# A change to a kernel

A Trainium2 kernel in Tile for eight cores. Each change is traced through the code before it is run; then its result is given, and at the end why.

## The inputs

From the reference program:

~~~python
kernel_name = 'mk_adaln_d1_jaxref_r8_bed3bb'
_drawn_inputs = setup_float32
def setup_float32(seed: int=0):
    np.random.seed(seed)
    _w = jnp.asarray
    def _L0_attn_setup():
        import math
        import jax, jax.numpy as jnp
        import numpy as np
        B, S, D, H = (2, 256, 128, 16)
        HD = D // H
        key = jax.random.key(0)
        k1, k2, k3 = jax.random.split(key, 3)
        h = jax.random.normal(k1, (B, S, D), dtype=jnp.float32)
        Wqvk = jax.random.normal(k2, (D, 3 * D), dtype=jnp.float32) * (1.0 / math.sqrt(D))
        Wo = jax.random.normal(k3, (D, D), dtype=jnp.float32) * (1.0 / math.sqrt(D))
        return {'h': h, 'Wqvk': Wqvk, 'Wo': Wo}
    _L0_attn_in = _L0_attn_setup()
    def _L0_ffn_setup():
        import jax, jax.numpy as jnp
        import numpy as np
        B, S, D = (2, 256, 128)
        E, H, K = (8, 704, 2)
        N_RESERVED = 4
        key = jax.random.key(0)
        ks = jax.random.split(key, 5)
        scale = 0.02
        x = jax.random.normal(ks[0], (B, S, D), dtype=jnp.float32)
        gate_w = jax.random.normal(ks[1], (E, D), dtype=jnp.float32) * scale
        w1 = jax.random.normal(ks[2], (E, D, H), dtype=jnp.float32) * scale
        w3 = jax.random.normal(ks[3], (E, D, H), dtype=jnp.float32) * scale
        w2 = jax.random.normal(ks[4], (E, H, D), dtype=jnp.float32) * scale
        return {'x': x, 'gate_w': gate_w, 'w1': w1, 'w2': w2, 'w3': w3}
    _L0_ffn_in = _L0_ffn_setup()
    _L0_c = _w((lambda *s: np.random.randn(*s).astype(np.float32) * 0.05)(8, 128))
    _L0_wmod = _w((lambda *s: np.random.randn(*s).astype(np.float32) * 0.05)(128, 6 * 128) * 128 ** (-0.5))
    _d = {'L0_attn_h': _L0_attn_in['h'], 'L0_attn_Wqvk': _L0_attn_in['Wqvk'], 'L0_attn_Wo': _L0_attn_in['Wo'], 'L0_ffn_gate_w': _L0_ffn_in['gate_w'], 'L0_ffn_w1': _L0_ffn_in['w1'], 'L0_ffn_w2': _L0_ffn_in['w2'], 'L0_ffn_w3': _L0_ffn_in['w3'], 'L0_c': _L0_c, 'L0_wmod': _L0_wmod}
    _x0 = _d['L0_attn_h']
    _d['L0_attn_h'] = jax.random.normal(jax.random.fold_in(jax.random.key(0), 1), (8, 256, 128), dtype=_x0.dtype)
    del _x0
    return _d
def setup_float32(seed=0):
    import zlib
    import numpy as np
    out = dict(_drawn_inputs(seed))
    spreads = {}
    factors = {'L0_ffn_gate_w': 8.0, 'L0_ffn_w1': 8.0, 'L0_ffn_w2': 8.0, 'L0_ffn_w3': 8.0}
    for name, (base, spread) in spreads.items():
        noise = np.random.default_rng([zlib.crc32(name.encode()), seed]).standard_normal(out[name].shape)
        drawn = base * np.exp(spread * noise) if base else spread * noise
        out[name] = jnp.asarray(drawn.astype(out[name].dtype))
    for name, factor in factors.items():
        out[name] = (out[name] * factor).astype(out[name].dtype)
    return out
def setup_inputs():
    return {k: jnp.asarray(v).astype(jnp.bfloat16) for k, v in setup_float32(0).items()}
~~~

## The kernel

This version passes the check below.

~~~python
from contextlib import ExitStack
import numpy as np
from concourse import mybir, bass
CORES = ("core_a", "core_b", "hbm")
BF = mybir.dt.bfloat16
F32 = mybir.dt.float32
ALU = mybir.AluOpType
ACTF = mybir.ActivationFunctionType
X = mybir.AxisListType.X
E, H, NCH = 4, 704, 22
SCALE = 128.0 ** -0.5
def input_shard_spec():
    return {"L0_attn_h": (CORES, None, None), "L0_c": (CORES, None)}
def bc(ap, axis, n):
    ap = ap.unsqueeze(axis)
    shape = list(ap.shape)
    shape[axis] = n
    return ap.to_broadcast(shape)
def kernel(tc, ins, outs):
    nc = tc.nc
    out = outs[0]
    x, Wqvk, Wo = ins["L0_attn_h"], ins["L0_attn_Wqvk"], ins["L0_attn_Wo"]
    gw, w1, w2, w3 = ins["L0_ffn_gate_w"], ins["L0_ffn_w1"], ins["L0_ffn_w2"], ins["L0_ffn_w3"]
    c, wmod = ins["L0_c"], ins["L0_wmod"]
    V, S, G, T = nc.vector, nc.scalar, nc.gpsimd, nc.tensor
    with tc.sbuf_pool(name="sb", bufs=1) as sb, tc.psum_pool(name="ps", bufs=1) as ps, ExitStack() as ctx:
        _n = [0]
        ps2 = [None]
        ctx1 = ctx.enter_context(ExitStack())
        ctx2 = ctx.enter_context(ExitStack())
        def t_(shape, dt=BF, name=None):
            return sb.tile(shape, dt, name=name)
        def tmp(shape, dt=F32):
            _n[0] += 1
            return sb.tile(shape, dt, name=f"tmp{_n[0]}")
        def p_(tag, shape, dt=F32, pool=None):
            _n[0] += 1
            pool = ps if tag in ("sA", "sB") else ps2[0]
            if pool is None:
                pool = ps2[0] = ctx2.enter_context(tc.psum_pool(name="ps2", bufs=1))
            return pool.tile(shape, dt, name=f"ps{_n[0]}", tag=tag, bufs=1)
        xs = t_([128, 2, 128], BF, "xs")
        ccol = t_([128, 1], BF, "ccol")
        wm = t_([128, 768], BF, "wm")
        wq = t_([128, 384], BF, "wq")
        wo = t_([128, 128], BF, "wo")
        gwb = t_([128, 4], BF, "gwb")
        w1s = t_([128, E, H], BF, "w1s")
        w3s = t_([128, E, H], BF, "w3s")
        w2s = t_([128, NCH, 128], BF, "w2s")
        every = [t_([128, 8, 128], BF, f"every{i}") for i in range(2)]
        idb = t_([128, 128], BF, "idb")
        idf = tmp([128, 128])
        msk = t_([128, 128], BF, "msk")
        wqm = t_([128, 4, 128], BF, "wqm")
        vaug = t_([128, 2, 16, 9], BF, "vaug")
        half = tmp([128, 1])
        w2g = t_([128, NCH + 2, 128], BF, "w2g")
        w1f = w1s[:].rearrange("p e h -> p (e h)")
        w3f = w3s[:].rearrange("p e h -> p (e h)")
        ET = mybir.EngineType
        with tc.manual_schedule(engines={ET.PE, ET.DVE, ET.Activation, ET.Pool, ET.SP}), \
                tc.collective(replica_groups=[list(range(8))], shared_outs=[every[0][:], every[1][:]], sems=2) as cc:
            nc.sync.dma_start(out=xs[:], in_=x[0].rearrange("(t p) d -> p t d", p=128))
            nc.scalar.dma_start(out=ccol[:], in_=c.rearrange("o d -> d o"))
            nc.sync.dma_start(out=wm[:], in_=wmod[:, :])
            nc.sync.dma_start(out=wq[:], in_=Wqvk[:, :])
            nc.sync.dma_start(out=w1s[:], in_=w1[0:4].rearrange("e d h -> d e h"))
            nc.sync.dma_start(out=w3s[:], in_=w3[0:4].rearrange("e d h -> d e h"))
            nc.sync.dma_start(out=wo[:], in_=Wo[:, :])
            nc.sync.dma_start(out=gwb[:], in_=gw[0:4, :].rearrange("e d -> d e"))
            w2v = w2[0:4].rearrange("e h d -> (e h) d").rearrange("(c p) d -> p c d", p=128)
            nc.sync.dma_start(out=w2s[:, 0:11, :], in_=w2v[:, 0:11, :])
            nc.sync.dma_start(out=w2s[:, 11:22, :], in_=w2v[:, 11:22, :])
            S.preload_act_table_set("exp_and_others")
            zt = t_([128, 512], BF, "zt")
            V.memset(zt[:], 0.0)
            V.memset(idb[:], 1.0)
            V.memset(msk[:], 0.0)
            V.memset(half[:], -0.5)
            sts = [tmp([128, 9]) for _ in range(4)]
            for st in sts:
                V.memset(st[:, 6:8], 0.0)
                V.memset(st[:, 8:9], 128 * 1e-5)
            for e in range(E):
                V.memset(w2g[0:64, 6 * e, :] if e % 2 else w2g[64:128, 6 * e + 5, :], 0.0)
            V.memset(wqm[:], 0.0)
            V.memset(vaug[:, :, :, 8:9], 1.0)
            G.affine_select(idb[:], idb[:], [[1, 128]], ALU.is_equal, 0.0, base=0, channel_multiplier=-1)
            G.affine_select(msk[:], msk[:], [[1, 128]], ALU.is_ge, -1.0e30, base=0, channel_multiplier=-1)
            G.tensor_copy(idf[:], idb[:])
            def ln_stats(k, src):
                mv, rs = tmp([128, 2]), tmp([128, 1])
                V.bn_stats(sts[k][:, 0:6], src)
                V.bn_aggr(mv[:], sts[k][:])
                G.tensor_tensor(rs[:], mv[:, 1:2], half[:], ALU.pow)
                return mv, rs
            def premask(s_p):
                for gg in range(2):
                    T.matmul(s_p[:, gg, :], lhsT=idb[:], rhs=bc(msk[:], 1, 4), start=True, stop=False)
            def warm(ap, n=1):
                for _ in range(n):
                    T.matmul(ap, lhsT=zt[:, 0:128], rhs=zt[:], start=True, stop=True)
            sA, sB = p_("sA", [128, 2, 512]), p_("sB", [128, 2, 512])
            warm(sA[:, 0, :], 3)
            premask(sA)
            premask(sB)
            ps1 = ctx1.enter_context(tc.psum_pool(name="ps1", bufs=1))
            def b_(k, shape, dt=F32):
                _n[0] += 1
                return ps1.tile(shape, dt, name=f"b{_n[0]}", tag=f"b{k}", bufs=1)
            ln1 = [None, None]
            ln1[0] = ln_stats(0, xs[:, 0, :])
            th, sc = tmp([128, 1]), tmp([128, 1])
            S.activation(th[:], ccol[:], ACTF.Tanh, scale=0.5)
            V.scalar_tensor_tensor(sc[:], th[:], 1.0, ccol[:], ALU.add, ALU.mult)
            s3 = t_([128, 3], BF, "s3")
            r1, r2 = tmp([128, 1]), tmp([128, 1])
            st1, mv1, rs1 = sts[1], tmp([128, 2]), tmp([128, 1])
            V.bn_stats(st1[:, 0:6], xs[:, 1, :])
            V.tensor_copy(s3[:, 0:1], sc[:])
            V.bn_aggr(mv1[:], st1[:])
            V.tensor_tensor(r1[:], sc[:], s3[:, 0:1], ALU.subtract)
            G.tensor_tensor(rs1[:], mv1[:, 1:2], half[:], ALU.pow)
            ln1[1] = (mv1, rs1)
            mcol_p = b_(1, [128, 4])
            wrm = b_(4, [128, 512])
            for k, j in enumerate((1, 4, 0, 3)):
                T.matmul(mcol_p[:, k:k + 1], lhsT=wm[:, j * 128:(j + 1) * 128], rhs=s3[:, 0:1], start=True, stop=True)
            for j in range(4):
                S.copy(wqm[:].rearrange("p j (g jj e) -> p j g jj e", g=4, jj=4)[:, j, :, j, :],
                       wq[:, 0:128].rearrange("p (g jj e) -> p g jj e", g=4, jj=4)[:, :, j, :])
            mcol = tmp([128, 4])
            CA, CB, SA, SB = (mcol[:, k:k + 1] for k in range(4))
            hT, kT, qm, xns, hps = [], [], [], [], []
            for i in range(2):
                xns.append(t_([128, 128], BF, f"xn{i}"))
                hps.append(b_(2 + i, [128, 128], BF))
                hT.append(t_([128, 128], BF, f"hT{i}"))
                qm.append(t_([128, 4, 128], BF, f"qm{i}"))
                kT.append(t_([128, 128], BF, f"kT{i}"))
            def xnorm(i):
                mv, rs = ln1[i]
                V.tensor_scalar(xns[i][:], xs[:, i, :], mv[:, 0:1], rs[:], ALU.subtract, ALU.mult)
                T.transpose(hps[i][:], xns[i][:], idb[:])
            warm(wrm[:], 1)
            xnorm(0)
            warm(wrm[:], 1)
            V.tensor_scalar(mcol[:, 0:2], mcol_p[:, 0:2], 0.5, 1.0, ALU.mult, ALU.add)
            V.tensor_scalar(mcol[:, 2:4], mcol_p[:, 2:4], 0.5, None, ALU.mult)
            V.tensor_copy(s3[:, 1:2], r1[:])
            xnorm(1)
            V.tensor_tensor(r2[:], r1[:], s3[:, 1:2], ALU.subtract)
            V.tensor_scalar(hT[0][:], hps[0][:], CA, SA, ALU.mult, ALU.add)
            S.activation(hT[1][:], hps[1][:], ACTF.Identity, scale=CA, bias=SA)
            V.tensor_copy(s3[:, 2:3], r2[:])
            k0 = b_(1, [128, 128])
            T.matmul(k0[:], lhsT=wq[:, 256:384], rhs=hT[0][:], start=True, stop=True)
            qa = b_(2, [128, 256])
            for j in range(2):
                T.matmul(qa[:, j * 128:(j + 1) * 128], lhsT=wqm[:, j, :], rhs=hT[0][:], start=True, stop=True)
            qb = b_(3, [128, 256])
            for j in range(2):
                T.matmul(qb[:, j * 128:(j + 1) * 128], lhsT=wqm[:, j + 2, :], rhs=hT[0][:], start=True, stop=True)
            k1 = b_(1, [128, 128])
            T.matmul(k1[:], lhsT=wq[:, 256:384], rhs=hT[1][:], start=True, stop=True)
            v0 = b_(4, [128, 128])
            T.matmul(v0[:], lhsT=hT[0][:], rhs=wq[:, 128:256], start=True, stop=True)
            S.copy(kT[0][:], k0[:])
            V.tensor_copy(qm[0][:, 0:2, :].rearrange("p j s -> p (j s)"), qa[:])
            S.copy(qm[0][:, 2:4, :].rearrange("p j s -> p (j s)"), qb[:])
            q1 = b_(2, [128, 512])
            for j in range(4):
                T.matmul(q1[:, j * 128:(j + 1) * 128], lhsT=wqm[:, j, :], rhs=hT[1][:], start=True, stop=True)
            V.tensor_copy(kT[1][:], k1[:])
            V.tensor_copy(qm[1][:].rearrange("p j s -> p (j s)"), q1[:])
            V.tensor_copy(vaug[:, 0, :, 0:8], v0[:].rearrange("p (h e) -> p h e", e=8))
            P = {}
            def score_mm(s_p, i, tt, gp, masked):
                for gg in range(2):
                    g = 2 * gp + gg
                    T.matmul(s_p[:, gg, :], lhsT=kT[tt][32 * g:32 * g + 32, :],
                             rhs=qm[i][32 * g:32 * g + 32].rearrange("p j s -> p (j s)"), start=not masked, stop=True)
            def expo(s_p, i, tt, gp):
                pt = t_([128, 8, 128], BF, f"P{i}{tt}{gp}")
                S.activation(pt[:].rearrange("p h s -> p (h s)"), s_p[:].rearrange("p a b -> p (a b)"), ACTF.Exp, scale=SCALE)
                P[(i, tt, gp)] = pt
            def av(o_p, i, gp):
                tts = [0] if i == 0 else [1, 0]
                for k in range(8):
                    h = 8 * gp + k
                    for n, tt in enumerate(tts):
                        T.matmul(o_p[:, h, :], lhsT=P[(i, tt, gp)][:, k, :], rhs=vaug[:, tt, h, :],
                                 start=(n == 0), stop=(n == len(tts) - 1))
            rds, flags = {}, {}
            ons, oTs, x2, lns, xn2s, h2, h2f, cws = {}, {}, {}, {}, {}, {}, {}, {}
            def normalize(i, o_p):
                on = t_([128, 16, 8], BF, f"on{i}")
                rd = tmp([128, 16])
                V.reciprocal(rd[:], o_p[:, :, 8])
                rds[i] = rd
                V.tensor_tensor(on[:], o_p[:, :, 0:8], bc(rd[:], 2, 8), ALU.mult)
                ons[i] = on
            def mid_t(i):
                oT_p = p_("m", [128, 128], BF)
                T.transpose(oT_p[:], ons[i][:].rearrange("p h e -> p (h e)"), idb[:])
                oT = t_([128, 128], BF, f"oT{i}")
                V.tensor_copy(oT[:], oT_p[:])
                oTs[i] = oT
            def mid_wo(i):
                wo_p = p_("m", [128, 128])
                T.matmul(wo_p[:], lhsT=oTs[i][:], rhs=wog[:], start=True, stop=True)
                x2[i] = tmp([128, 128])
                V.tensor_tensor(x2[i][:], wo_p[:], xs[:, i, :], ALU.add)
            def mid_ln(i):
                lns[i] = ln_stats(2 + i, x2[i][:])
            def mid_xn(i):
                mv, rs = lns[i]
                xn2s[i] = tmp([128, 128])
                V.tensor_scalar(xn2s[i][:], x2[i][:], mv[:, 0:1], rs[:], ALU.subtract, ALU.mult)
            def mid_h(i):
                hp = p_("m", [128, 128])
                T.transpose(hp[:], xn2s[i][:], idf[:])
                h2[i] = t_([128, 128], BF, f"h2{i}")
                V.tensor_scalar(h2[i][:], hp[:], CB, SB, ALU.mult, ALU.add)
                h2f[i] = tmp([128, 128])
                S.activation(h2f[i][:], hp[:], ACTF.Identity, scale=CB, bias=SB)
            gst = {}
            def gate(i, stage):
                if stage == 0:
                    lg_p = p_("m", [128, 4])
                    T.matmul(lg_p[:], lhsT=h2f[i][:], rhs=gwT[:], start=True, stop=True)
                    lg = lgs[i]
                    V.tensor_copy(lg[:, 0:4], lg_p[:])
                    gst[i] = [tmp([128, 8]), tmp([128, 1]), tmp([128, 4]), tmp([128, 4]), tmp([128, 4])]
                    cws[i] = tmp([128, 4])
                    return
                m8, hs, dl, th_, mk = gst[i]
                lg = lgs[i]
                if stage == 1:
                    V.max(m8[:], lg[:])
                elif stage == 2:
                    V.tensor_tensor(hs[:], m8[:, 0:1], m8[:, 1:2], ALU.add)
                    V.tensor_scalar(mk[:], lg[:, 0:4], m8[:, 1:2], 0.5, ALU.is_ge, ALU.mult)
                elif stage == 5:
                    S.activation(th_[:], dl[:], ACTF.Tanh, scale=0.5)
                elif stage == 3:
                    V.scalar_tensor_tensor(dl[:], lg[:, 0:4], 2.0, hs[:].to_broadcast([128, 4]), ALU.mult, ALU.subtract)
                elif stage == 4:
                    V.scalar_tensor_tensor(cws[i][:], th_[:], 1.0, mk[:], ALU.add, ALU.mult)
            def check(i):
                rd, top, ne, bad = rds[i], tmp([128, 16]), tmp([128, 16]), tmp([128, 1])
                V.tensor_scalar(top[:], rd[:], 1.0e30, None, ALU.min)
                V.scalar_tensor_tensor(ne[:], rd[:], 1.0e-30, top[:], ALU.max, ALU.not_equal, accum_out=bad[:])
                cnt = p_("m", [1, 1])
                T.matmul(cnt[:], lhsT=bad[:], rhs=onef[:], start=True, stop=True)
                fi = t_([1, 1], mybir.dt.int32, f"flag{i}")
                V.tensor_scalar(fi[:], cnt[:], 0.5, None, ALU.is_gt)
                flags[i] = fi
            def exact(i):
                T_, nh = 128 * (i + 1), 4 // (i + 1)
                oall = tmp([128, 16, 9])
                S.preload_act_table_set("exp_and_others")
                for h0 in range(0, 16, nh):
                    g = h0 // 4
                    s_p = p_("o", [128, nh, T_])
                    for k in range(nh):
                        j = (h0 + k) % 4
                        for tt in range(i + 1):
                            dst = s_p[:, k, tt * 128:(tt + 1) * 128]
                            if tt == i:
                                T.matmul(dst, lhsT=msk[:], rhs=idb[:], start=True, stop=False)
                            T.matmul(dst, lhsT=qm[i][32 * g:32 * g + 32, j, :], rhs=kT[tt][32 * g:32 * g + 32, :],
                                     start=tt != i, stop=True)
                    nm = sb.tile([128, nh], F32, name=f"nm{i}{h0}", tag=f"nm{i}", bufs=1)
                    V.tensor_reduce(nm[:], s_p[:], axis=X, op=ALU.max, negate=True)
                    V.tensor_scalar(nm[:], nm[:], SCALE, None, ALU.mult)
                    pn = sb.tile([128, nh, T_], BF, name=f"pn{i}{h0}", tag=f"pn{i}", bufs=1)
                    for k in range(nh):
                        S.activation(pn[:, k, :], s_p[:, k, :], ACTF.Exp, bias=nm[:, k:k + 1], scale=SCALE)
                    pT_p = p_("m", [128, nh, T_], BF)
                    for k in range(nh):
                        for tt in range(i + 1):
                            T.transpose(pT_p[:, k, tt * 128:(tt + 1) * 128], pn[:, k, tt * 128:(tt + 1) * 128], idb[:])
                    pT = sb.tile([128, nh, T_], BF, name=f"pT{i}{h0}", tag=f"pT{i}", bufs=1)
                    V.tensor_copy(pT[:], pT_p[:])
                    ov = p_("m", [128, nh, 9])
                    for k in range(nh):
                        for tt in range(i + 1):
                            T.matmul(ov[:, k, :], lhsT=pT[:, k, tt * 128:(tt + 1) * 128], rhs=vaug[:, tt, h0 + k, :],
                                     start=tt == 0, stop=tt == i)
                    V.tensor_copy(oall[:, h0:h0 + nh, :], ov[:])
                S.preload_act_table_set("silu_and_others")
                rd = tmp([128, 16])
                V.reciprocal(rd[:], oall[:, :, 8])
                on = t_([128, 16, 8], BF, f"onx{i}")
                V.tensor_tensor(on[:], oall[:, :, 0:8], bc(rd[:], 2, 8), ALU.mult)
                oT_p = p_("m", [128, 128], BF)
                T.transpose(oT_p[:], on[:].rearrange("p h e -> p (h e)"), idb[:])
                oT = t_([128, 128], BF, f"oTx{i}")
                V.tensor_copy(oT[:], oT_p[:])
                wo_p = p_("m", [128, 128])
                T.matmul(wo_p[:], lhsT=oT[:], rhs=wog[:], start=True, stop=True)
                x2x = tmp([128, 128])
                V.tensor_tensor(x2x[:], wo_p[:], xs[:, i, :], ALU.add)
                mv, rs = ln_stats(2 + i, x2x[:])
                xn = tmp([128, 128])
                V.tensor_scalar(xn[:], x2x[:], mv[:, 0:1], rs[:], ALU.subtract, ALU.mult)
                hp = p_("m", [128, 128])
                T.transpose(hp[:], xn[:], idf[:])
                hb, hf = t_([128, 128], BF, f"h2x{i}"), tmp([128, 128])
                V.tensor_scalar(hb[:], hp[:], CB, SB, ALU.mult, ALU.add)
                V.tensor_scalar(hf[:], hp[:], CB, SB, ALU.mult, ALU.add)
                lg_p = p_("m", [128, 4])
                T.matmul(lg_p[:], lhsT=hf[:], rhs=gwT[:], start=True, stop=True)
                lg, m8, hs, dl, th_, mk, cw = lgs[i], tmp([128, 8]), tmp([128, 1]), tmp([128, 4]), tmp([128, 4]), tmp([128, 4]), tmp([128, 4])
                V.tensor_copy(lg[:, 0:4], lg_p[:])
                V.max(m8[:], lg[:])
                V.tensor_tensor(hs[:], m8[:, 0:1], m8[:, 1:2], ALU.add)
                V.tensor_scalar(mk[:], lg[:, 0:4], m8[:, 1:2], 0.5, ALU.is_ge, ALU.mult)
                V.scalar_tensor_tensor(dl[:], lg[:, 0:4], 2.0, hs[:].to_broadcast([128, 4]), ALU.mult, ALU.subtract)
                S.activation(th_[:], dl[:], ACTF.Tanh, scale=0.5)
                V.scalar_tensor_tensor(cw[:], th_[:], 1.0, mk[:], ALU.add, ALU.mult)
                y = None
                for q in range(0, NCH, 2):
                    ab_p = p_("o", [128, 2, 256])
                    for wsel, wf in enumerate((w1f, w3f)):
                        for k in range(2):
                            T.matmul(ab_p[:, wsel, k * 128:(k + 1) * 128], lhsT=wf[:, (q + k) * 128:(q + k + 1) * 128], rhs=hb[:],
                                     start=True, stop=True)
                    sl = sb.tile([128, 256], BF, name=f"slx{i}{q}", tag=f"slx{i}", bufs=1)
                    hh = sb.tile([128, 2, 128], BF, name=f"hhx{i}{q}", tag=f"hhx{i}", bufs=1)
                    S.activation(sl[:], ab_p[:, 0, :], ACTF.Silu)
                    V.tensor_tensor(hh[:].rearrange("p a b -> p (a b)"), sl[:], ab_p[:, 1, :], ALU.mult)
                    for k in range(2):
                        for sl_ in SLOTS[q + k]:
                            e = sl_ // 6
                            if sl_ % 6 == 0:
                                y = p_("m", [128, 128])
                            T.matmul(y[:], lhsT=hh[:, k, :], rhs=w2g[:, sl_, :], start=(sl_ % 6 == 0), stop=(sl_ % 6 == 5))
                            if sl_ % 6 == 5:
                                V.scalar_tensor_tensor(acc[i][:] if e == 3 else x2x[:], y[:], cw[:, e:e + 1], x2x[:], ALU.mult, ALU.add)
            def guard(i):
                fl = nc.values_load(flags[i][0:1, 0:1], engines=[ET.PE, ET.DVE, ET.Activation, ET.Pool], min_val=0, max_val=1)
                with tc.If(fl == 1):
                    exact(i)
            def w2scale(es):
                for e in es:
                    c0, odd = (11 * e + 1) // 2, e % 2
                    if odd:
                        G.tensor_tensor(w2g[64:128, 6 * e, :], w2s[64:128, c0 - 1, :], gB[64:128, 1, :], ALU.mult)
                    G.tensor_tensor(w2g[:, 6 * e + odd:6 * e + odd + 5, :], w2s[:, c0:c0 + 5, :], bc(gB[:, 1, :], 1, 5), ALU.mult)
                    if not odd:
                        G.tensor_tensor(w2g[0:64, 6 * e + 5, :], w2s[0:64, c0 + 5, :], gB[0:64, 1, :], ALU.mult)
            SLOTS = {}
            for ch in range(NCH):
                SLOTS[ch] = [ch] if ch < 5 else [5, 6] if ch == 5 else [ch + 1] if ch < 16 else [17, 18] if ch == 16 else [ch + 2]
            GR = [list(range(q0, min(q0 + 4, NCH))) for q0 in range(0, NCH, 4)]
            abp, hhs, acc, ypt = {}, {}, {}, {}
            YB = {0: "ooom", 1: "omom"}
            def ab_mm(i, q):
                ab_p = p_("s" + "ABC"[(6 * i + q) % 3], [128, 2, 512])
                for wsel, wf in enumerate((w1f, w3f)):
                    for k, ch in enumerate(GR[q]):
                        T.matmul(ab_p[:, wsel, k * 128:(k + 1) * 128], lhsT=wf[:, ch * 128:(ch + 1) * 128], rhs=h2[i][:],
                                 start=True, stop=True)
                abp[(i, q)] = ab_p
            sls = {}
            def silu(i, q):
                n = len(GR[q])
                sls[(i, q)] = sb.tile([128, 512], BF, name=f"sl{i}{q}", tag="sl", bufs=4)
                S.activation(sls[(i, q)][:, 0:n * 128], abp[(i, q)][:, 0, 0:n * 128], ACTF.Silu)
            def glu(i, q):
                n = len(GR[q])
                ab_p = abp[(i, q)]
                sl = sls[(i, q)]
                hh = sb.tile([128, 4, 128], BF, name=f"hh{i}{q}", tag="hh", bufs=4)
                V.tensor_tensor(hh[:].rearrange("p a b -> p (a b)")[:, 0:n * 128], sl[:, 0:n * 128], ab_p[:, 1, 0:n * 128], ALU.mult)
                hhs[(i, q)] = hh
            YS = {0: {0: ("o", 3), 18: ("m", 1)}, 1: {0: ("o", 2), 12: ("m", 1), 18: ("o", 1)}}
            def y_mm(i, q):
                if q == 0:
                    acc[i] = x2[i]
                for k, ch in enumerate(GR[q]):
                    for sl_ in SLOTS[ch]:
                        e = sl_ // 6
                        if sl_ in YS[i]:
                            tag, n = YS[i][sl_]
                            yt = p_(tag, [128, n, 128])
                            for j in range(n):
                                ypt[(i, e + j)] = yt[:, j, :]
                        T.matmul(ypt[(i, e)], lhsT=hhs[(i, q)][:, k, :], rhs=w2g[:, sl_, :],
                                 start=(sl_ % 6 == 0), stop=(sl_ % 6 == 5))
            def combine(i, e):
                nacc = tmp([128, 128]) if e < 3 else t_([128, 128], BF, f"mine{i}")
                V.scalar_tensor_tensor(nacc[:], ypt[(i, e)], cws[i][:, e:e + 1], acc[i][:], ALU.mult, ALU.add)
                acc[i] = nacc
            def send(i):
                inc = cc.remote_dma_broadcast_einops(every[i][:], acc[i][:], remote_sem=cc.sems[i], repeat="R (q e) f -> S (R q) e f", sizes={"e": 8})
                cc.wait_inc(cc.sems[i], inc, acquire=[every[i][:]])
                nc.sync.dma_start(out=out[:, i * 128:(i + 1) * 128, :].rearrange("r (q e) d -> r q (e d)", e=8), in_=every[i][:].rearrange("p e f -> p (e f)"))
            score_mm(sA, 0, 0, 0, True)
            expo(sA, 0, 0, 0)
            score_mm(sB, 0, 0, 1, True)
            expo(sB, 0, 0, 1)
            gB_p = b_(1, [128, 2, 128])
            for k in range(3):
                T.matmul(gB_p[:], lhsT=s3[:, k:k + 1].to_broadcast([128, 128]),
                         rhs=wm[:].rearrange("p (a b d) -> p a b d", a=2, b=3)[:, :, 2, :],
                         start=(k == 0), stop=(k == 2))
            v1 = b_(4, [128, 128])
            T.matmul(v1[:], lhsT=hT[1][:], rhs=wq[:, 128:256], start=True, stop=True)
            sg, ab, gB = tmp([128, 2, 128]), tmp([128, 2, 128]), tmp([128, 2, 128])
            V.tensor_scalar(sg[:], gB_p[:], 0.0, 0.5, ALU.is_ge, ALU.subtract)
            V.tensor_copy(vaug[:, 1, :, 0:8], v1[:].rearrange("p (h e) -> p h e", e=8))
            V.scalar_tensor_tensor(ab[:], gB_p[:], 2.0, sg[:], ALU.mult, ALU.mult)
            V.scalar_tensor_tensor(gB[:], ab[:], 0.5, sg[:], ALU.max, ALU.mult)
            gwT = tmp([128, 4])
            onef = tmp([128, 1])
            G.memset(onef[:], 1.0)
            wog = t_([128, 128], BF, "wog")
            G.tensor_tensor(wog[:], wo[:], gB[:, 0, :], ALU.mult)
            G.tensor_copy(gwT[:], gwb[:])
            lgs = [tmp([128, 8]), tmp([128, 8])]
            for i in range(2):
                G.memset(lgs[i][:, 4:8], -3.0e38)
            ctx1.close()
            o0 = p_("o", [128, 16, 9])
            m0 = p_("m", [128, 512])
            sC = p_("sC", [128, 2, 512])
            premask(sC)
            score_mm(sC, 1, 1, 0, True)
            expo(sC, 1, 1, 0)
            sA2 = p_("sA", [128, 2, 512])
            score_mm(sA2, 1, 0, 0, False)
            expo(sA2, 1, 0, 0)
            av(o0, 0, 0)
            av(o0, 0, 1)
            warm(m0[:], 2)
            normalize(0, o0)
            sB2 = p_("sB", [128, 2, 512])
            premask(sB2)
            score_mm(sB2, 1, 1, 1, True)
            expo(sB2, 1, 1, 1)
            mid_t(0)
            sC2 = p_("sC", [128, 2, 512])
            score_mm(sC2, 1, 0, 1, False)
            expo(sC2, 1, 0, 1)
            S.preload_act_table_set("silu_and_others")
            mid_wo(0)
            wA = p_("sA", [128, 2, 512])
            warm(wA[:, 0, :], 2)
            mid_ln(0)
            o1 = p_("o", [128, 16, 9])
            av(o1, 1, 0)
            warm(wA[:, 0, :], 3)
            mid_xn(0)
            w2scale([0])
            mid_h(0)
            av(o1, 1, 1)
            normalize(1, o1)
            ab_mm(0, 0)
            silu(0, 0)
            mid_t(1)
            ab_mm(0, 1)
            silu(0, 1)
            mid_wo(1)
            glu(0, 0)
            gate(0, 0)
            ab_mm(0, 2)
            silu(0, 2)
            w2scale([1])
            mid_ln(1)
            gate(0, 1)
            glu(0, 1)
            gate(0, 2)
            check(0)
            y_mm(0, 0)
            ab_mm(0, 3)
            mid_xn(1)
            gate(0, 3)
            silu(0, 3)
            gate(0, 5)
            glu(0, 2)
            mid_h(1)
            y_mm(0, 1)
            ab_mm(0, 4)
            gate(0, 4)
            silu(0, 4)
            w2scale([2, 3])
            glu(0, 3)
            gate(1, 0)
            y_mm(0, 2)
            ab_mm(0, 5)
            silu(0, 5)
            gate(1, 1)
            glu(0, 4)
            gate(1, 2)
            check(1)
            y_mm(0, 3)
            ab_mm(1, 0)
            silu(1, 0)
            combine(0, 0)
            glu(0, 5)
            gate(1, 3)
            y_mm(0, 4)
            ab_mm(1, 1)
            silu(1, 1)
            gate(1, 5)
            combine(0, 1)
            glu(1, 0)
            gate(1, 4)
            y_mm(0, 5)
            ab_mm(1, 2)
            silu(1, 2)
            combine(0, 2)
            glu(1, 1)
            combine(0, 3)
            guard(0)
            send(0)
            for q in range(6):
                if q + 3 < 6:
                    ab_mm(1, q + 3)
                    silu(1, q + 3)
                y_mm(1, q)
                if q + 2 < 6:
                    glu(1, q + 2)
                if q == 2:
                    combine(1, 0)
                if q == 3:
                    combine(1, 1)
            combine(1, 2)
            combine(1, 3)
            guard(1)
            send(1)
~~~

## The check

Each version is built for the chip and then run in the instruction-level simulator with its race detector on. The run must end, and the outputs must be finite and agree with the reference within bounds. A version can fail by a data race, a semaphore race, a deadlock, NaN or inf, wrong values, a read of memory that it has not written, or a refusal by the build. The simulator fills memory that was never written with NaN and refuses most reads of bytes that still belong to an earlier tile. Tile gives a tile its slot at its first write; tiles of one tag take their slots in the order in which the code first writes them, while other ready work may be reordered; a deadlock over slots is found when the kernel is built.

## Change 1, to the kernel above

~~~diff
--- before.py
+++ after.py
@@ -248,15 +248,18 @@
                     V.scalar_tensor_tensor(dl[:], lg[:, 0:4], 2.0, hs[:].to_broadcast([128, 4]), ALU.mult, ALU.subtract)
                 elif stage == 4:
                     V.scalar_tensor_tensor(cws[i][:], th_[:], 1.0, mk[:], ALU.add, ALU.mult)
+            bads = {}
             def check(i):
                 rd, top, ne, bad = rds[i], tmp([128, 16]), tmp([128, 16]), tmp([128, 1])
                 V.tensor_scalar(top[:], rd[:], 1.0e30, None, ALU.min)
                 V.scalar_tensor_tensor(ne[:], rd[:], 1.0e-30, top[:], ALU.max, ALU.not_equal, accum_out=bad[:])
+                bads[i] = bad
+            def load_flag():
                 cnt = p_("m", [1, 1])
-                T.matmul(cnt[:], lhsT=bad[:], rhs=onef[:], start=True, stop=True)
-                fi = t_([1, 1], mybir.dt.int32, f"flag{i}")
-                V.tensor_scalar(fi[:], cnt[:], 0.5, None, ALU.is_gt)
-                flags[i] = fi
+                for i in range(2):
+                    T.matmul(cnt[:], lhsT=bads[i][:], rhs=onef[:], start=i == 0, stop=i == 1)
+                V.tensor_scalar(flag[:], cnt[:], 0.5, None, ALU.is_gt)
+                return nc.values_load(flag[0:1, 0:1], engines=[ET.PE, ET.DVE, ET.Activation, ET.Pool], min_val=0, max_val=1)
             def exact(i):
                 T_, nh = 128 * (i + 1), 4 // (i + 1)
                 oall = tmp([128, 16, 9])
@@ -340,10 +343,6 @@
                             T.matmul(y[:], lhsT=hh[:, k, :], rhs=w2g[:, sl_, :], start=(sl_ % 6 == 0), stop=(sl_ % 6 == 5))
                             if sl_ % 6 == 5:
                                 V.scalar_tensor_tensor(acc[i][:] if e == 3 else x2x[:], y[:], cw[:, e:e + 1], x2x[:], ALU.mult, ALU.add)
-            def guard(i):
-                fl = nc.values_load(flags[i][0:1, 0:1], engines=[ET.PE, ET.DVE, ET.Activation, ET.Pool], min_val=0, max_val=1)
-                with tc.If(fl == 1):
-                    exact(i)
             def w2scale(es):
                 for e in es:
                     c0, odd = (11 * e + 1) // 2, e % 2
@@ -417,6 +416,7 @@
             V.scalar_tensor_tensor(gB[:], ab[:], 0.5, sg[:], ALU.max, ALU.mult)
             gwT = tmp([128, 4])
             onef = tmp([128, 1])
+            flag = t_([1, 1], mybir.dt.int32, "flag")
             G.memset(onef[:], 1.0)
             wog = t_([128, 128], BF, "wog")
             G.tensor_tensor(wog[:], wo[:], gB[:, 0, :], ALU.mult)
@@ -516,8 +516,6 @@
             combine(0, 2)
             glu(1, 1)
             combine(0, 3)
-            guard(0)
-            send(0)
             for q in range(6):
                 if q + 3 < 6:
                     ab_mm(1, q + 3)
@@ -527,9 +525,13 @@
                     glu(1, q + 2)
                 if q == 2:
                     combine(1, 0)
+                    fl = load_flag()
                 if q == 3:
                     combine(1, 1)
             combine(1, 2)
             combine(1, 3)
-            guard(1)
+            with tc.If(fl == 1):
+                exact(0)
+                exact(1)
+            send(0)
             send(1)
~~~

### Trace

1. The diff in order.
- `check(i)` keeps its two DVE instructions and stores `bad` in `bads[i]`. Its "m" PSUM tile, its matmul and its int32 write go away.
- New `load_flag()`: one "m" tile `cnt` [1,1], two PE matmuls accumulating into it, one DVE write of `flag`, then `values_load` on PE, DVE, Activation and Pool.
- `guard(i)` is deleted, with its two `values_load` calls and two `tc.If` blocks.
- `flag` is a new [1,1] int32 SBUF tile, made beside `onef`.
- `guard(0)` and `send(0)` leave their place after `combine(0, 3)`.
- `fl = load_flag()` is placed in the last loop at `q == 2`, after `combine(1, 0)`.
- One `tc.If(fl == 1)` around `exact(0)` and `exact(1)` follows `combine(1, 3)`. Both sends come after it.

2. Names and first reads. `bads[0]` is written by `check(0)` and `bads[1]` by `check(1)`. Both calls stand before `y_mm(0, 3)`, so before the last loop. `onef` is filled by `G.memset(onef[:], 1.0)`. `flag` is written by DVE inside `load_flag` before `values_load` reads it. `fl` is bound at `q == 2` and used after the loop, so Python finds it. No unwritten read shows here.

3. Operands. `bads[i][:]` is [128,1] fp32 and `onef` is [128,1] fp32, so the product is [1,1] fp32 in PSUM. The pair uses `start=i == 0, stop=i == 1`: the first clears and overwrites, the second adds. The sum of both halves' bad counts exceeds 0.5 exactly when either half has a bad entry. DVE reads PSUM and writes int32 in SBUF, as the removed line did. All are legal.

4. Does the `first_mm` of `cnt` clear bits that another open group needs? The Trainium skill's page on PSUM states that `first_mm` clears the whole 2 KiB bank over the quadrants written. That matters only if `cnt` shares a bank with an open group. PSUM tiles are padded to a bank, so the question becomes which tile holds the "m" slot at that moment.

5. The "m" slot. `p_` passes `tag=tag, bufs=1`, so all "m" tiles share one slot, taken in the code's order of first write. Users up to the last loop: `m0`, `mid_t`, `mid_wo`, `mid_h`, `gate(i, 0)`, and `YS[0]` at slot 18. In the old kernel `check(0)` and `check(1)` were among them and stood before `y_mm(0, 4)`, where slot 18 opens.

6. The last loop by hand. `YS[1]` is `{0: ("o", 2), 12: ("m", 1), 18: ("o", 1)}`, so expert 2 of half 1 takes "m" at slot 12. `GR[0]` = 0..3, `GR[1]` = 4..7, `GR[2]` = 8..11, `GR[3]` = 12..15, `GR[4]` = 16..19, `GR[5]` = 20, 21.
- q=0: channels 0..3 give slots 0, 1, 2, 3; the "o" tile opens.
- q=1: channel 4 gives 4, channel 5 gives 5 and 6, channel 6 gives 7, channel 7 gives 8.
- q=2: channels 8, 9, 10, 11 give `[ch + 1]` = 9, 10, 11, 12. Slot 12 makes a new "m" tile and starts expert 2 with `start=(sl_ % 6 == 0)`.
- q=3: channels 12..15 give 13, 14, 15, 16, all into that "m" tile.
- q=4: channel 16 gives `[17, 18]`; slot 17 is the `stop` matmul of expert 2, and slot 18 opens an "o" tile.
- q=5: slots 22 and 23 finish expert 3.

7. Who reads that "m" tile? `combine(1, 2)` reads `ypt[(1, 2)]`, and it stands after the loop. The tile's accessors therefore run from the slot 12 matmul at q=2, through slots 13 to 17 at q=3 and q=4, to the DVE read after q=5. The slot is free only after all of these.

8. Where does `cnt` fall? In the trip q=2 the order is `ab_mm(1, 5)`, `silu(1, 5)`, `y_mm(1, 2)`, `glu(1, 4)`, `combine(1, 0)`, `load_flag()`. Slot 12 has already been written by `y_mm(1, 2)`, so `cnt` is the next "m" tile. Its first write must wait for release of `ypt[(1, 2)]`.

9. Can the release come first? The body runs under `tc.manual_schedule(engines={ET.PE, ET.DVE, ET.Activation, ET.Pool, ET.SP})`, which takes in PE and DVE, so their instructions stand in written order. On PE the two `cnt` matmuls precede slots 13..17. On DVE `V.tensor_scalar(flag[:], ...)` precedes `combine(1, 2)`. The `cnt` matmul waits for `combine(1, 2)`; that waits for the slot 17 matmul; that stands behind the `cnt` matmul on PE. The cycle closes. A second one runs on DVE, where the flag write waits for `cnt` and stands ahead of `combine(1, 2)`.

10. Is there an escape? If PE could move slots 13 to 17 and DVE `combine(1, 2)` ahead of the flag, the slot would be freed. Reordering is for work not fixed by hand, and the line above fixes both engines. A second buffer would also break the cycle, but `bufs=1` is given explicitly. Step 4's shared-bank question does not arise, since `cnt` never receives the slot while expert 2 holds it.

11. `combine(1, 0)` reads the "o" tile (experts 0 and 1), which is separate, so it offers no release of "m".

12. Remaining places. The merged `If` runs `exact(0)` and `exact(1)` in sequence after `combine(1, 3)`. At that point every `YS[1]` reader has been issued, so "o" and "m" can pass on. `exact(0)` writes `acc[0]`, which is `mine0`, before the moved `send(0)`; that order is right for values. `w2g`, `qm`, `kT`, `xs` and `lgs` still hold their data. The sends still use `cc.sems[0]` and `cc.sems[1]`, each with its own `every[i]`, so the move shares no semaphore between them.

13. Weighing. Values, operands and semaphores show no fault. The slot cycle over "m" is independent of data and timing and is met while slots are being assigned, so it comes first. The forecast is a deadlock found at build: `cnt` wants the only "m" slot while expert 2 of half 1 is still accumulating in it.

Verdict before the run: it deadlocks (chance of passing: 4 in 100).

### Result

The version deadlocked.

~~~text
concourse.bass_interp.DeadlockException: Deadlock detected!
Tile ps103_665 (needed by I-666, InstMatmult from kernel.py::260) is waiting for a slot of tag 'm' of pool 'ps2' (bufs=1); all of that tag's slots are held by ps101_659.
If the tiles on a line above must be live at the same time, raise bufs= for their tag or give some of them another tag.
Core 0, ins I-667, InstMatmult from kernel.py::260 deadlocked waiting for instruction I-666, InstMatmult from kernel.py::260 to start in instruction I-667
Core 0, ins I-668, InstTensorScalarPtr from kernel.py::261 deadlocked waiting for instruction I-667, InstMatmult from kernel.py::260 to complete in instruction I-668
Core 0, ins I-670, InstTensorLoad from kernel.py::262 deadlocked waiting for instruction I-668, InstTensorScalarPtr from kernel.py::261 to complete in instruction I-670
Core 0, ins I-671, InstTensorLoad from kernel.py::262 deadlocked waiting for instruction I-668, InstTensorScalarPtr from kernel.py::261 to complete in instruction I-671
Core 0, ins I-672, InstTensorLoad from kernel.py::262 deadlocked waiting for instruction I-667, InstMatmult from kernel.py::260 to start in instruction I-672
Core 0, ins I-676, InstRegisterAlu from kernel.py::262 deadlocked waiting for instruction I-672, InstTensorLoad from kernel.py::262 to start in instruction I-676
Core 0, ins I-678, InstRegisterAlu from kernel.py::262 deadlocked waiting for instruction I-672, InstTensorLoad from kernel.py::262 to start in instruction I-678
Core 0, ins I-678, InstRegisterAlu from kernel.py::262 deadlocked waiti
~~~

## Trying a fix

Steps 8 and 9 found it: `ps103_665` is `cnt`, wanted by I-666 at line 260, while `ps101_659`, opened at slot 12, holds "m". I-668, line 261, is the flag write; the log is cut. `cnt` must come after `combine(0, 3)` and before slot 12.

~~~diff
--- before.py
+++ after.py
@@ -524,7 +524,8 @@
                 if q + 2 < 6:
                     glu(1, q + 2)
+                if q == 1:
+                    fl = load_flag()
                 if q == 2:
                     combine(1, 0)
-                    fl = load_flag()
                 if q == 3:
                     combine(1, 1)
~~~

At the end of trip 1 the last "m" tile is expert 3 of half 0, already read by `combine(0, 3)`. The flag write then frees `cnt` before slot 12 opens in trip 2, so both engines' orders agree. No tile is added. The remaining risks are loaded registers kept across four more trips, and a fault in the merged `If` or the sends that the deadlock hid. The operands and orders traced there show none. Chance of passing: 88 in 100.

The patched version passed the check.

The run confirms that with `load_flag()` at `q == 1` the build ends and the check passes, merged `If` and moved sends included; it was not run on a chip. The run does not show that the flag was ever 1, so it does not show `exact(0)` and `exact(1)` executing inside the merged `If`. The patch cures the fault: one "m" slot serves both tiles in turn. The sentence before the diff that `cnt` must come after `combine(0, 3)` and before slot 12 is too narrow. By the code, a place after `check(1)` and before `y_mm(0, 4)`, or one after `combine(1, 2)` and before the `If`, also avoids the cycle; neither was run. The joint flag and the single `If` stay. The flag is loaded one trip earlier, and slot 12 now waits for the flag write.

## Why change 1 failed

The rule that decides the case is that tiles of one tag take a slot in the code's order of first write, and a slot is freed only by its tile's last accessor. The single slot comes from `bufs=1` in `p_`. Before the change, `check(0)` and `check(1)` took "m" before `y_mm(0, 4)` opened slot 18, so neither stood between a y tile in "m" and its reader.

On a chip. The build stops while the instructions are being ordered, so no program exists and nothing reaches a chip.

The trace in hindsight. Steps 6 to 9 decided it, and they hold. Steps 9 and 10 rest on an inference that `tc.manual_schedule` keeps PE and DVE in written order; the message supports this on PE, where I-672, a load of the flag that does not read `cnt`, waits for I-667 to start. The printed lines do not reach slots 13 to 17 or `combine(1, 2)`. Step 10's remark that a second buffer would break the cycle was not run. The doubts closed in steps 2, 3 and 12 concern `flag`, the accumulation and the moved sends; the patched version keeps those lines and passed.

To carry over. When a call that takes a tile of a one-slot tag is moved, find which tile of that tag was first written just before the new place, and check that none of its remaining accessors stands, in an engine's fixed order, behind an instruction that waits for the new tile, directly or through other engines.
